# A change to a kernel

A Trainium2 kernel in raw Bass. Each change is traced through the code before it is run; then its result is given, and at the end why.

## The inputs

From the reference program:

~~~python
kernel_name = 'mk_conv_preact_d2_conv_nhwc384_r4_81de7d'
_drawn_inputs = setup_inputs
def setup_inputs(seed: int=0):
    np.random.seed(seed)
    _w = jnp.asarray
    def _rec_inputs():
        import jax
        import jax.numpy as jnp
        _gk = jax.random.key(seed)
        x = -0.0001476 + 0.9999 * jax.random.normal(jax.random.fold_in(_gk, 1), (32, 56, 56, 96), jnp.float32)
        return x
    x = _rec_inputs()
    def _L0_conv_setup():
        import jax, jax.numpy as jnp
        import numpy as np
        B, H, W, C = (32, 56, 56, 96)
        HEADS, K, PAD, STRIDE = (12, 3, 1, 2)
        KK = K * K
        key = jax.random.key(seed)
        ks = jax.random.split(key, 5)
        x = jax.random.normal(ks[0], (B, H, W, C), jnp.float32)
        W_v = jax.random.normal(ks[1], (C, C), jnp.float32) / np.float32(np.sqrt(C))
        W_a = jax.random.normal(ks[2], (C, KK * KK * HEADS), jnp.float32) / np.float32(np.sqrt(C))
        b_a = jnp.zeros((KK * KK * HEADS,), jnp.float32)
        W_o = jax.random.normal(ks[3], (C, C), jnp.float32) / np.float32(np.sqrt(C))
        b_o = jnp.zeros((C,), jnp.float32)
        return {'x': x, 'W_v': W_v, 'W_a': W_a, 'b_a': b_a, 'W_o': W_o, 'b_o': b_o}
    _L0_conv_all = _L0_conv_setup()
    _L0_conv_in = {k: v for k, v in _L0_conv_all.items() if k in ('W_v', 'W_a', 'b_a', 'W_o', 'b_o')}
    del _L0_conv_all
    def _L1_conv_setup():
        import jax, jax.numpy as jnp
        import numpy as np
        from jax import lax
        key = jax.random.key(seed)
        k1, k2 = jax.random.split(key)
        x = jax.random.normal(k1, (16, 28, 28, 96), dtype=jnp.float32)
        w = jax.random.normal(k2, (3, 3, 96, 1), dtype=jnp.float32)
        return {'x': x, 'w': w}
    _L1_conv_all = _L1_conv_setup()
    _L1_conv_in = {k: v for k, v in _L1_conv_all.items() if k in ('w',)}
    del _L1_conv_all
    return {'x': x, 'L0_conv_W_v': _L0_conv_in['W_v'], 'L0_conv_W_a': _L0_conv_in['W_a'], 'L0_conv_b_a': _L0_conv_in['b_a'], 'L0_conv_W_o': _L0_conv_in['W_o'], 'L0_conv_b_o': _L0_conv_in['b_o'], 'L1_conv_w': _L1_conv_in['w']}
def setup_inputs(seed=0):
    import zlib
    import numpy as np
    out = dict(_drawn_inputs(seed))
    spreads = {'L0_conv_b_a': (0.0, 0.58), 'L0_conv_b_o': (0.0, 0.1)}
    factors = {}
    for name, (base, spread) in spreads.items():
        noise = np.random.default_rng([zlib.crc32(name.encode()), seed]).standard_normal(out[name].shape)
        drawn = base * np.exp(spread * noise) if base else spread * noise
        out[name] = jnp.asarray(drawn.astype(out[name].dtype))
    for name, factor in factors.items():
        out[name] = (out[name] * factor).astype(out[name].dtype)
    return out
~~~

## The kernel

This version passes the check below.

~~~python
import concourse.bass as bass
from concourse import mybir
from contextlib import ExitStack
BATCH, SIDE, CH = 32, 56, 96
HEADS, DIM, TAPS = 12, 8, 3
GROUP = 3
WIN = SIDE // 2
GRID = WIN + 1
PIX = SIDE * SIDE
PAD_P = SIDE + 2
PAD_V = SIDE + 3
TP, TT = 112, PIX // 112
HALF = WIN // 2
UNIT = HALF * WIN
ROWS = (HALF + 1, HALF)
PIX0 = (0, SIDE // 2 - 1)
PIXN = (SIDE // 2 + 2, SIDE // 2 + 1)
V_ROWS = 2 * (HALF - 1) + 5
KK = TAPS * TAPS
QN = KK * HEADS
PN = TAPS * HEADS
CHUNK = 448
SCALE = float(DIM) ** -0.5
AXIS = {
    0: [(0, [(0, 1, 0)]), (1, [(0, 1, 1)]), (2, [(0, 1, 2)])],
    1: [(0, [(0, 2, 0)]), (1, [(0, 2, 1)]), (2, [(0, 2, 2), (1, 0, 0)]), (3, [(1, 0, 1)]), (4, [(1, 0, 2)])],
}
CLASSES = [(1, 1), (1, 0), (0, 1), (0, 0)]
TERMS = [(c, rv, cv, [(r, cols[0], TAPS if len(cols) == 2 else cols[0][1]) for r in rows])
         for c, (pr, pc) in enumerate(CLASSES) for rv, rows in AXIS[pr] for cv, cols in AXIS[pc]]
SLOTS = len(TERMS) // 2
LAST = [max(n for n, t in enumerate(TERMS) if t[0] == c) // 2 for c in range(4)]
BODY = 2 * SLOTS
LAG = 3
PRODUCTS = 4
V_CUTS = ((0, 8, 16, 23, 30), (0, 8, 15, 22, 29))
PARTS = 2
STACKED = PARTS * (TAPS + 1) * HEADS
SELS = TAPS + 1
PART_UP = 4096.0
V, LOG, IN, OUT, GA, GB = "values", "logits", "in", "out", "mean", "variance"
MAX, SUM, INV = "maximum", "sum", "inverse"
SUB, MUL, LOW = "less the maximum", "times the inverse", "second part"
EXP, UP, HIGH = "exponential", "scaled up", "first part"
AT = {
    "not pre": (0, 24, 28, 31, 34, 37, 41, 44, 47, 50, 53, 56),
    V: ((32, 33, 34, 35), (64, 64, 65, 66)),
    LOG: ((16, 17, 18, 19, 20, 21, 22, 23, 24), (42, 43, 45, 46, 48, 49, 51, 52, 54)),
    IN: (7, 8, 10, 10, 11, 11, 11),
    OUT: (57, 58, 59, 60, 61, 62, 63),
    GA: (12, 6),
    GB: (14, 10),
    "gn scale": (14, 10),
    "squares": (12, 6),
    "pooled": (12, 38),
    "pool normed": (14, 40),
    MAX: ((25, 26, 26, 27), (56, 57, 57, 58)),
    SUB: ((28, 29, 30, 31, 32, 33, 34, 35, 36), (59, 59, 60, 61, 62, 63, 64, 65, 66)),
    EXP: ((31, 34, 37), (62, 65, 67)),
    SUM: ((38, 39, 39, 40), (68, 69, 70, 71)),
    INV: ((41, 42), (72, 73)),
    UP: ((42,), (74,)),
    MUL: ((43, 43, 44, 45, 46, 47, 51, 52, 53), (75, 75, 76, 77, 78, 79, 83, 84, 85)),
    HIGH: ((46, 49, 53), (78, 81, 85)),
    LOW: ((48, 49, 50, 54, 55, 56, 57, 58, 59), (80, 81, 82, 86, 87, 88, 89, 90, 91)),
    "normed": (18, 36),
    "start x1": 4,
    "start acc": 3,
    "rimmed": 12,
    "taps": (*range(13, 25), *range(28, 38), *range(42, 56)),
}
PRE = [g for g in range(BODY)
       if TERMS[2 * (g % SLOTS)][0] == TERMS[2 * (g % SLOTS) + 1][0] and g not in AT["not pre"]]
assert len(AT["taps"]) == 4 * KK
def pieces(*kinds):
    return sorted([(at % BODY, at // BODY, kind, h, n) for kind in kinds for h in range(2)
                   for n, at in enumerate(AT[kind][h])], key=lambda p: p[0])
USES = sorted(pieces(V, LOG) + [(at, 0, kind, g, 0) for kind in (GA, GB) for g, at in enumerate(AT[kind])]
              + [(at, 0, kind, 0, n) for kind in (IN, OUT) for n, at in enumerate(AT[kind])], key=lambda p: p[0])
assert len(USES) % 2 == 0
SOFT = pieces(MAX, SUM, INV)
FINE = pieces(SUB, MUL, LOW)
SMOOTH = pieces(EXP, UP, HIGH)
def done(listed, home, *what):
    n = next(n for n, p in enumerate(listed) if p[2:] == what)
    return upto(len(listed), home + listed[n][1], n + 1)
def upto(per_body, i, n):
    return (i + 1) * per_body + n
def build_program(nc, x, W_v, W_a, b_a, W_o, b_o, w_conv, ident, group, select, out):
    F32, F16 = mybir.dt.float32, mybir.dt.float16
    ALU, ACT, AX = mybir.AluOpType, mybir.ActivationFunctionType, mybir.AxisListType
    ctx = ExitStack()
    with ctx:
        def sb(name, shape, dt=F32):
            return ctx.enter_context(nc.sbuf_tensor(name, shape, dt))
        def sem(name):
            return ctx.enter_context(nc.semaphore(name))
        idn = sb("idn", [TP, TP])
        grp = sb("grp", [CH, CH])
        sel = sb("sel", [STACKED, SELS, CH], F16)
        wv = sb("wv", [CH, CH])
        wo = sb("wo", [CH, CH])
        wa = sb("wa", [CH, KK, KK, HEADS])
        ba = sb("ba", [QN, KK])
        bo = sb("bo", [CH, 1])
        wc = sb("wc", [CH, KK])
        sg = sb("sg", [CH, KK])
        sg2 = sb("sg2", [CH, KK])
        half_neg = sb("half_neg", [CH, 1])
        eps = sb("eps", [CH, 1])
        quarter = sb("quarter", [CH, 1])
        tok_in = sb("tok_in", [TP, TT, CH])
        tok_out = sb("tok_out", [TP, 2, 4, CH])
        X0 = sb("X0", [CH, PIX])
        XN = sb("XN", [CH, PIXN[0], SIDE])
        X1 = sb("X1", [CH, SIDE, SIDE])
        ACC = sb("ACC", [CH, SIDE, SIDE])
        XP = sb("XP", [CH, PAD_P, PAD_P])
        VAL = [sb(f"VAL{h}", [CH, V_ROWS, PAD_V]) for h in range(2)]
        pc = sb("pc", [CH, PIXN[0], WIN])
        pooled = sb("pooled", [CH, ROWS[0], WIN])
        att = [sb(f"att{h}", [QN, KK, ROWS[h] * WIN]) for h in range(2)]
        top = [sb(f"top{h}", [QN, ROWS[h] * WIN]) for h in range(2)]
        parts = [sb(f"part{p}", [QN, KK, ROWS[0], GRID], F16) for p in range(PARTS)]
        stack = [sb(f"stack{h}", [STACKED, TAPS, KK, HALF + 1, GRID], F16) for h in range(2)]
        prod = sb("prod", [CH, PRODUCTS, 2, UNIT])
        sums = sb("sums", [CH, 2, 7])
        squares = sb("squares", [CH, 2, 2])
        spill = sb("spill", [CH, 7])
        nmean = sb("nmean", [CH, 2])
        gvar = sb("gvar", [CH, 2])
        gve = sb("gve", [CH, 2])
        rstd = sb("rstd", [CH, 2])
        rstd_4 = sb("rstd_4", [CH, 1])
        shift = sb("shift", [CH, 2])
        bc = [ctx.enter_context(nc.psum_tensor(f"bc{b}", [128, 2, 512], F32)) for b in range(2)]
        acc = [ctx.enter_context(nc.psum_tensor(f"acc{b}", [128, 512], F32)) for b in range(2)]
        side = [ctx.enter_context(nc.psum_tensor(f"side{b}", [128, 512], F32)) for b in range(2)]
        weights_in = sem("weights_in")
        weights_up = sem("weights_up")
        pads_zero = sem("pads_zero")
        bcast_full = sem("bcast_full")
        prod_ready = sem("prod_ready")
        summed = sem("summed")
        y_added = sem("y_added")
        side_full = sem("side_full")
        side_read = sem("side_read")
        xn_ready = sem("xn_ready")
        pool_step = sem("pool_step")
        pool_normed = sem("pool_normed")
        soft_step = sem("soft_step")
        fine_step = sem("fine_step")
        smooth_step = sem("smooth_step")
        pre_added = sem("pre_added")
        stacked = [sem(f"stacked{h}") for h in range(2)]
        gn_square = sem("gn_square")
        gn_scale = sem("gn_scale")
        acc_init = sem("acc_init")
        x1_init = sem("x1_init")
        xp_ready = sem("xp_ready")
        tapped = sem("tapped")
        x_in = sem("x_in")
        y_out = [sem(f"y_out{b}") for b in range(2)]
        N_W = 8 + KK
        N_PADS = 10
        RESTACK = 16 * 4 * PARTS * TAPS // 2
        x_v = x.rearrange("b h w c -> b (h w) c").rearrange("b (p t) c -> b p t c", t=TT)
        out_v = out.rearrange("b h w c -> b (h w) c").rearrange("b (p t) c -> b p t c", t=TT)
        X0t = X0[:, :].rearrange("c (p t) -> c t p", t=TT)
        ACCf = ACC[:, :, :].rearrange("c h w -> c (h w)")
        ACCt = ACCf.rearrange("c (p t) -> c t p", t=TT)
        X0i = X0[:, :].rearrange("c (h w) -> c h w", w=SIDE)
        wa_in = X1[:, :, :].rearrange("c h w -> c (h w)")[:, 0:KK * QN]
        def a4(h):
            return att[h][:, :, :].rearrange("r k (i j) -> r k i j", j=WIN)
        def use_on(use, s1, s2, cv):
            _, late, kind, which, _ = use
            if kind == OUT or (kind in (GA, GB) and which == 1):
                return cv
            return s2 if late else s1
        def chunks(kind, g):
            return 1 if g else (7 if kind == GA else 2)
        def store_no(i, k):
            return 16 * ((4 - k % 2) * (i - 1) + k // 2 + 1)
        def until(eng, sm, value):
            if not isinstance(value, int) or value > 0:
                eng.wait_ge(sm, value)
        def skip(eng, sm, n=1):
            eng.drain().then_inc(sm, n)
        def steps(eng, body):
            body(-1, True, False, False)
            body(0, True, True, False)
            with eng.Fori(1, BATCH - 1) as i:
                body(i, True, True, True)
            body(BATCH - 1, False, True, True)
            body(BATCH, False, False, True)
        block = ctx.enter_context(nc.Block())
        @block.sync
        def _(sp):
            for dst, src in ((idn[:, :], ident), (grp[:, :], group), (wv[:, :], W_v), (wo[:, :], W_o),
                             (bo[:, :], b_o.rearrange("(c o) -> c o", o=1)),
                             (wa_in, W_a)):
                sp.dma_start(dst, src).then_inc(weights_in, 16)
            sp.dma_start(tok_in[0:STACKED, 0:SELS, :], select).then_inc(weights_in, 16)
            ba_v = b_a.rearrange("(n q k) -> q n k", n=HEADS, q=KK)
            for q in range(KK):
                sp.dma_start(ba[q * HEADS:(q + 1) * HEADS, :], ba_v[q]).then_inc(weights_in, 16)
            sp.dma_start(wc[:, :], w_conv).then_inc(weights_in, 16)
            for b in range(2):
                sp.sem_inc(y_out[b], 16)
            sp.wait_ge(weights_up, 2)
            def restack(home, h):
                for p, (sm, pieces, last) in enumerate(((smooth_step, SMOOTH, (HIGH, h, 2)), (fine_step, FINE, (LOW, h, KK - 1)))):
                    until(sp, sm, done(pieces, home, *last))
                    for q in range(TAPS):
                        sp.dma_start(stack[h][p * PN:(p + 1) * PN, q, :, 0:ROWS[h], :],
                                     parts[p][q * PN:(q + 1) * PN, :, 0:ROWS[h], :]).then_inc(stacked[h], 16)
                        row = PARTS * PN + p * HEADS
                        n = ROWS[h] * GRID - 1
                        sp.dma_start(
                            stack[h][row:row + HEADS, q].rearrange("r (a b) i j -> r a b (i j)", b=TAPS)[:, :, 2, 0:n],
                            parts[p][q * PN:q * PN + HEADS].rearrange("r (a b) i j -> r a b (i j)", b=TAPS)[:, :, 0, 1:n + 1],
                        ).then_inc(stacked[h], 16)
            def body(i, s1, s2, cv):
                if s1:
                    until(sp, side_full, done(USES, i - 1, IN, 0, 6))
                    sp.dma_start(tok_in[:, :, :], x_v[i + 1]).then_inc(x_in, 16)
                if s2:
                    restack(i - 1, 1)
                if s1:
                    restack(i, 0)
            steps(sp, body)
            for b in range(2):
                sp.wait_ge(y_out[b], store_no(BATCH + 1, b))
        @block.gpsimd
        def _(pool):
            nc.gpsimd.memset(half_neg[:, :], -0.5).then_inc(pads_zero, 1)
            nc.gpsimd.memset(quarter[:, :], 0.25).then_inc(pads_zero, 1)
            nc.gpsimd.memset(eps[:, :], 1e-5).then_inc(pads_zero, 1)
            nc.gpsimd.memset(XP[:, :, :], 0.0).then_inc(pads_zero, 1)
            for h in range(2):
                nc.gpsimd.memset(VAL[h][:, :, :], 0.0).then_inc(pads_zero, 1)
                nc.gpsimd.memset(stack[h][:, :, :, :, :], 0.0).then_inc(pads_zero, 1)
            for p in range(PARTS):
                nc.gpsimd.memset(parts[p][:, :, :, :], 0.0).then_inc(pads_zero, 1)
            pool.wait_ge(pads_zero, N_PADS)
            def pooling(i, h):
                n = 0 if h == 0 else 2
                until(pool, side_read, done(USES, i, IN, 0, 6))
                until(pool, pool_step, upto(4, i, n))
                r0 = 2 * (HALF if h else 0)
                nr = 2 * min(ROWS[h], WIN)
                xv = X0i[:, r0:r0 + nr, :].rearrange("c r (w two) -> c r w two", two=2)
                nc.gpsimd.tensor_tensor(pc[:, 0:nr, :], xv[:, :, :, 0], xv[:, :, :, 1],
                                        ALU.add).then_inc(pool_step, 1)
                until(pool, pool_step, upto(4, i, n + 1))
                until(pool, side_full, done(USES, i if h else i - 1, LOG, 1 - h, KK - 1))
                pv = pc[:, 0:nr, :].rearrange("c (r two) w -> c r two w", two=2)
                nc.gpsimd.tensor_tensor(pooled[:, 0:ROWS[h], :], pv[:, :, 0, :], pv[:, :, 1, :],
                                        ALU.add).then_inc(pool_step, 1)
            def fine(home, what, h, k):
                if what == SUB:
                    if k == 0:
                        until(pool, soft_step, done(SOFT, home, MAX, h, 3))
                    nc.gpsimd.tensor_tensor(att[h][:, k, :], att[h][:, k, :], top[h][:, :],
                                            ALU.subtract).then_inc(fine_step, 1)
                elif what == MUL:
                    if k == 0:
                        until(pool, smooth_step, done(SMOOTH, home, UP, h, 0))
                    nc.gpsimd.tensor_tensor(att[h][:, k, :], att[h][:, k, :], top[h][:, :],
                                            ALU.mult).then_inc(fine_step, 1)
                else:
                    until(pool, smooth_step, done(SMOOTH, home, HIGH, h, k // 3))
                    nc.gpsimd.tensor_tensor(parts[1][:, k, 0:ROWS[h], 0:WIN], a4(h)[:, k], parts[0][:, k, 0:ROWS[h], 0:WIN],
                                            ALU.subtract).then_inc(fine_step, 1)
            def pre_add(i, g):
                until(pool, prod_ready, upto(BODY, i, g + 1))
                p = prod[:, g % PRODUCTS, :, :]
                nc.gpsimd.tensor_tensor(p[:, 0, :], p[:, 0, :], p[:, 1, :], ALU.add).then_inc(pre_added, 1)
            def norm_scale(i, g):
                n = 0 if g else 3
                c = slice(g, g + 1)
                until(pool, side_read, done(USES, i, GB, g, 0))
                nc.gpsimd.tensor_tensor(gve[:, c], eps[:, :], gvar[:, c], ALU.subtract).then_inc(gn_scale, 1)
                until(pool, gn_scale, upto(7, i, n + 1))
                nc.gpsimd.tensor_tensor(rstd[:, c], gve[:, c], half_neg[:, :], ALU.pow).then_inc(gn_scale, 1)
                until(pool, gn_scale, upto(7, i, n + 2))
                nc.gpsimd.tensor_tensor(shift[:, c], nmean[:, c], rstd[:, c], ALU.mult).then_inc(gn_scale, 1)
                if g == 0:
                    nc.gpsimd.tensor_tensor(rstd_4[:, :], rstd[:, c], quarter[:, :], ALU.mult).then_inc(gn_scale, 1)
            def body(i, s1, s2, cv):
                for g in range(BODY):
                    h, s = divmod(g, SLOTS)
                    for at, late, *what in FINE:
                        if at == g:
                            if s2 if late else s1:
                                fine(i - late, *what)
                            else:
                                skip(pool, fine_step)
                    for at, do, sm, n, which in ((AT["gn scale"][1], lambda: norm_scale(i, 1), gn_scale, 3, cv),
                                                 (AT["gn scale"][0], lambda: norm_scale(i, 0), gn_scale, 4, s1),
                                                 (AT["pooled"][0], lambda: pooling(i, 0), pool_step, 2, s1),
                                                 (AT["pooled"][1], lambda: pooling(i, 1), pool_step, 2, s1)):
                        if at == g:
                            if which:
                                do()
                            else:
                                skip(pool, sm, n)
                    if g in PRE:
                        if s2:
                            pre_add(i, g)
                        elif g == PRE[0]:
                            skip(pool, pre_added, len(PRE))
            steps(pool, body)
        @block.scalar
        def _(act):
            act.wait_ge(weights_in, 16 * N_W)
            act.wait_ge(pads_zero, N_PADS)
            def read_use(i, n, late, kind, which, k):
                bank = side[n % 2]
                until(act, side_full, upto(len(USES), i, n + 1))
                if kind == V:
                    h = which
                    r0, r1 = V_CUTS[h][k], V_CUTS[h][k + 1]
                    if k == 0:
                        until(act, prod_ready, upto(BODY, i, 0 if h else SLOTS))
                    top_row = 1 - h
                    ins = nc.scalar.activation(
                        VAL[h][:, top_row + r0:top_row + r1, 1:1 + SIDE],
                        bank[0:CH, 0:(r1 - r0) * SIDE].rearrange("c (r w) -> c r w", w=SIDE), ACT.Identity)
                elif kind == LOG:
                    h, cols = which, ROWS[which] * WIN
                    until(act, fine_step, done(FINE, i - 1, LOW, h, k))
                    ins = nc.scalar.activation(att[h][:, k, :], bank[0:QN, 0:cols],
                                               ACT.Identity, bias=ba[:, k:k + 1])
                elif kind == IN:
                    if k == 0:
                        until(act, x1_init, upto(1, i, 1))
                        until(act, pool_step, upto(4, i, 0))
                    ins = nc.scalar.activation(X0t[:, 4 * k:4 * k + 4, :],
                                               bank[0:CH, 0:4 * TP].rearrange("c (t p) -> c t p", t=4), ACT.Identity,
                                               accum_out=sums[:, 0, k:k + 1])
                elif kind == OUT:
                    act.wait_ge(y_out[k % 2], store_no(i, k))
                    ins = nc.scalar.activation(tok_out[:, k % 2, :, :],
                                               bank[0:TP, 0:4 * CH].rearrange("p (t c) -> p t c", t=4), ACT.Identity)
                else:
                    g = which
                    n_in = chunks(kind, g)
                    ins = nc.scalar.activation(spill[:, 0:n_in], bank[0:CH, 0:n_in], ACT.Identity,
                                               accum_out=(nmean if kind == GA else gvar)[:, g:g + 1])
                ins.then_inc(side_read, 1)
            def store(i, k):
                until(act, side_read, done(USES, i, OUT, 0, k))
                act.dma_start(out_v[i - 1, :, 4 * k:4 * k + 4, :], tok_out[:, k % 2, :, :]).then_inc(y_out[k % 2], 16)
            def smooth(home, what, h, n):
                if what == EXP:
                    a = att[h][:, 3 * n:3 * n + 3, :]
                    until(act, fine_step, done(FINE, home, SUB, h, 3 * n + 2))
                    ins = nc.scalar.activation(a, a, ACT.Exp, scale=SCALE)
                elif what == UP:
                    until(act, soft_step, done(SOFT, home, INV, h, 1))
                    ins = nc.scalar.activation(top[h][:, :], top[h][:, :], ACT.Identity, scale=PART_UP)
                else:
                    until(act, fine_step, done(FINE, home, MUL, h, 3 * n + 2))
                    if n == 0:
                        until(act, stacked[1 - h], RESTACK * (home + 1 + h))
                        until(act, bcast_full, upto(BODY, home, BODY if h else SLOTS))
                    ins = nc.scalar.activation(parts[0][:, 3 * n:3 * n + 3, 0:ROWS[h], 0:WIN], a4(h)[:, 3 * n:3 * n + 3],
                                               ACT.Identity)
                ins.then_inc(smooth_step, 1)
            def normed(i, h):
                if h == 0:
                    until(act, gn_scale, upto(7, i, 7))
                until(act, side_read, done(USES, i if h else i - 1, V, 1 - h, 3))
                rows = slice(PIX0[h], PIX0[h] + PIXN[h])
                nc.scalar.activation(XN[:, 0:PIXN[h], :], X0i[:, rows, :], ACT.Identity,
                                     bias=shift[:, 0:1], scale=rstd[:, 0:1]).then_inc(xn_ready, 1)
            def pool_norm(i, h):
                until(act, gn_scale, upto(7, i, 7))
                until(act, pool_step, upto(4, i, 2 * h + 2))
                p = pooled[:, 0:ROWS[h], :]
                nc.scalar.activation(p, p, ACT.Identity, bias=shift[:, 0:1],
                                     scale=rstd_4[:, :]).then_inc(pool_normed, 1)
            def start_acc(i):
                until(act, y_added, upto(8, i, 0))
                nc.scalar.activation(ACC[:, :, :], X1[:, :, :], ACT.Identity, accum_out=sums[:, 1, 0:1]).then_inc(acc_init, 1)
            def square_1(i):
                until(act, side_read, done(USES, i, GA, 1, 0))
                until(act, tapped, upto(36, i, 0))
                nc.scalar.activation(XP[:, 1:1 + SIDE, 1:1 + SIDE], ACC[:, :, :], ACT.Square, bias=nmean[:, 1:2],
                                     accum_out=squares[:, 1, 0:1]).then_inc(gn_square, 1)
            def square_0(i, n):
                if n == 0:
                    until(act, side_read, done(USES, i, GA, 0, 0))
                    until(act, side_read, done(USES, i - 1, V, 1, 3))
                else:
                    until(act, gn_square, upto(3, i, 2))
                rows = slice(n * WIN, (n + 1) * WIN)
                nc.scalar.activation(XN[:, 0:WIN, :], X0i[:, rows, :], ACT.Square, bias=nmean[:, 0:1],
                                     accum_out=squares[:, 0, n:n + 1]).then_inc(gn_square, 1)
            def start_x1(i):
                until(act, acc_init, upto(1, i, 1))
                until(act, side_read, done(USES, i - 1, IN, 0, 6))
                nc.scalar.activation(X1[:, :, :], X0i, ACT.Identity, bias=bo[:, 0:1]).then_inc(x1_init, 1)
            def rimmed(i):
                until(act, gn_scale, upto(7, i, 3))
                nc.scalar.activation(XP[:, 1:1 + SIDE, 1:1 + SIDE], ACC[:, :, :], ACT.Identity,
                                     bias=shift[:, 1:2], scale=rstd[:, 1:2]).then_inc(xp_ready, 1)
            def body(i, s1, s2, cv):
                more = [(at, smooth, (i - late, *what), smooth_step, s2 if late else s1) for at, late, *what in SMOOTH]
                more += [(AT["squares"][0], square_0, (i, n), gn_square, s1) for n in range(2)]
                more += [(AT["start acc"], start_acc, (i,), acc_init, cv), (AT["start x1"], start_x1, (i,), x1_init, s2),
                        (AT["squares"][1], square_1, (i,), gn_square, cv), (AT["rimmed"], rimmed, (i,), xp_ready, cv),
                        (AT["pool normed"][0], pool_norm, (i, 0), pool_normed, s1), (AT["pool normed"][1], pool_norm, (i, 1), pool_normed, s1)]
                more += [(AT["normed"][h], normed, (i, h), xn_ready, s1) for h in range(2)]
                for g in range(BODY):
                    for n, use in enumerate(USES):
                        if use[0] == g:
                            if use_on(use, s1, s2, cv):
                                read_use(i, n, *use[1:])
                            else:
                                skip(act, side_read)
                            if use[2] == OUT and cv:
                                store(i, use[4])
                    for at, do, what, sm, on in more:
                        if at == g:
                            if on:
                                do(*what)
                            else:
                                skip(act, sm)
            steps(act, body)
        @block.vector
        def _(dve):
            dve.wait_ge(weights_in, 16 * N_W)
            nc.vector.tensor_copy(wa[:, :, :, :], wa_in.rearrange("c (n q k) -> c k q n", n=HEADS, q=KK)).then_inc(
                weights_up, 1)
            nc.vector.tensor_copy(sel[:, :, :], tok_in[0:STACKED, 0:SELS, :]).then_inc(weights_up, 1)
            nc.vector.tensor_scalar(wc[:, :], wc[:, :], -1.0, 1.0, ALU.max, ALU.min).then_inc(weights_up, 1)
            dve.wait_ge(weights_up, 3)
            nc.vector.tensor_scalar(sg[:, :], wc[:, :], 0.0, None, ALU.is_gt).then_inc(weights_up, 1)
            nc.vector.tensor_scalar(sg2[:, :], wc[:, :], 0.0, None, ALU.is_lt).then_inc(weights_up, 1)
            dve.wait_ge(weights_up, 5)
            nc.vector.tensor_tensor(sg[:, :], sg[:, :], sg2[:, :], ALU.subtract).then_inc(weights_up, 1)
            dve.wait_ge(weights_up, 6)
            nc.vector.tensor_tensor(sg[:, :], sg[:, :], wc[:, :], ALU.subtract).then_inc(weights_up, 1)
            dve.wait_ge(weights_up, 7)
            nc.vector.tensor_tensor(sg[:, :], sg[:, :], wc[:, :], ALU.add).then_inc(weights_up, 1)
            dve.wait_ge(weights_up, 8)
            dve.wait_ge(pads_zero, N_PADS)
            def product(i, g):
                h, s = divmod(g, SLOTS)
                if s == 0:
                    until(dve, side_read, done(USES, i - 1, V, h, 3))
                (_, r0, c0, _), (_, r1, c1, _) = TERMS[2 * s:2 * s + 2]
                v0 = VAL[h][:, r0:r0 + 2 * HALF - 1:2, c0:c0 + 2 * WIN - 1:2]
                v = bass.AP(v0.tensor, v0.offset, [v0.ap[0], [(r1 - r0) * PAD_V + c1 - c0, 2], *v0.ap[1:]])
                until(dve, bcast_full, upto(BODY, i, g + 1))
                until(dve, summed, upto(BODY, i, g + 1 - PRODUCTS))
                b = bc[g % 2][0:CH, :, 0:UNIT].rearrange("c a (i j) -> c a i j", j=WIN)
                nc.vector.tensor_tensor(prod[:, g % PRODUCTS, :, :].rearrange("c a (i j) -> c a i j", j=WIN),
                                        b, v, ALU.mult).then_inc(prod_ready, 1)
            def add_class(i, h, c):
                until(dve, summed, upto(BODY, i, h * SLOTS + LAST[c] + 1))
                if h == 0 and c == 0:
                    until(dve, x1_init, upto(1, i, 1))
                pr, pq = CLASSES[c]
                r0 = 2 * HALF * h + pr
                xv = X1[:, r0:r0 + 2 * HALF - 1:2, pq:pq + 2 * WIN - 1:2]
                nc.vector.tensor_tensor(xv, acc[c % 2][0:CH, 0:UNIT].rearrange("c (i j) -> c i j", j=WIN), xv,
                                        ALU.add).then_inc(y_added, 1)
            def soft(home, what, h, n):
                w = ROWS[h] * WIN
                c = slice(n * w // 4, (n + 1) * w // 4)
                by_window = att[h][:, :, :].rearrange("r k n -> r n k")
                if what == MAX:
                    if n == 0:
                        until(dve, side_read, done(USES, home, LOG, h, KK - 1))
                        until(dve, fine_step, done(FINE, home - 1, MUL, h, KK - 1))
                    ins = nc.vector.tensor_reduce(top[h][:, c], by_window[:, c, :], AX.X, ALU.max)
                elif what == SUM:
                    if n == 0:
                        until(dve, smooth_step, done(SMOOTH, home, EXP, h, 2))
                    ins = nc.vector.tensor_reduce(top[h][:, c], by_window[:, c, :], AX.X, ALU.add)
                else:
                    c = slice(n * w // 2, (n + 1) * w // 2)
                    until(dve, soft_step, done(SOFT, home, SUM, h, 2 * n + 1))
                    ins = nc.vector.reciprocal(top[h][:, c], top[h][:, c])
                ins.then_inc(soft_step, 1)
            def tap(i, n):
                t, part = divmod(n, 4)
                ty, tx = divmod(t, TAPS)
                r0 = part * (SIDE // 4)
                if n == 0:
                    until(dve, xp_ready, upto(1, i, 1))
                until(dve, tapped, upto(36, i, n - 3))
                a = ACC[:, r0:r0 + SIDE // 4, :]
                nc.vector.scalar_tensor_tensor(a, XP[:, r0 + ty:r0 + ty + SIDE // 4, tx:tx + SIDE], sg[:, t:t + 1], a,
                                               ALU.mult, ALU.add).then_inc(tapped, 1)
            add_at = {min(LAST[c] + LAG + 1, SLOTS - 1): c for c in range(3)}
            def body(i, s1, s2, cv):
                plan = [(at, soft, (i - late, *what), soft_step, s2 if late else s1) for at, late, *what in SOFT]
                plan += [(at, tap, (i, n), tapped, cv) for n, at in enumerate(AT["taps"])]
                for g in range(BODY):
                    h, s = divmod(g, SLOTS)
                    if s2:
                        product(i, g)
                    elif s == 0 and s1:
                        skip(dve, prod_ready, SLOTS)
                        skip(dve, y_added, 4)
                    if s2 and s in add_at:
                        add_class(i, h, add_at[s])
                    if s == 2 and (s2 if h else cv):
                        add_class(i if h else i - 1, 1 - h, 3)
                    for at, do, what, sm, on in plan:
                        if at == g:
                            if on:
                                do(*what)
                            else:
                                skip(dve, sm)
            steps(dve, body)
        @block.tensor
        def _(pe):
            pe.wait_ge(weights_in, 16 * N_W)
            pe.wait_ge(weights_up, 2)
            pe.wait_ge(pads_zero, N_PADS)
            def fill_use(i, n, late, kind, which, k):
                bank = side[n % 2]
                until(pe, side_read, upto(len(USES), i, n - 1))
                if kind == V:
                    h = which
                    r0, r1 = V_CUTS[h][k], V_CUTS[h][k + 1]
                    if k == 0:
                        until(pe, xn_ready, upto(2, i - late, h + 1))
                    last = nc.tensor.matmul(bank[0:CH, 0:(r1 - r0) * SIDE], wv[:, :], XN[:, r0:r1, :],
                                            start=True, stop=True)
                elif kind == LOG:
                    h = which
                    if k == 0:
                        until(pe, pool_normed, upto(2, i, h + 1))
                    last = nc.tensor.matmul(bank[0:QN, 0:ROWS[h] * WIN], wa[:, k, :, :],
                                            pooled[:, 0:ROWS[h], :], start=True, stop=True)
                elif kind == IN:
                    if k == 0:
                        until(pe, x_in, 16 * (i + 2))
                    for t in range(4):
                        last = nc.tensor.transpose(bank[0:CH, t * TP:(t + 1) * TP], tok_in[:, 4 * k + t, :], idn[:, :])
                elif kind == OUT:
                    if k == 0:
                        until(pe, tapped, upto(36, i, 36))
                    for t in range(4):
                        last = nc.tensor.transpose(bank[0:TP, t * CH:(t + 1) * CH], ACCt[:, 4 * k + t, :],
                                                   idn[0:CH, 0:CH])
                else:
                    g = which
                    if kind == GB:
                        until(pe, gn_square, upto(3, i, 1 if g else 3))
                    elif g:
                        until(pe, acc_init, upto(1, i, 1))
                    else:
                        until(pe, side_read, done(USES, i, IN, 0, 6))
                    src = (sums if kind == GA else squares)[:, g, 0:chunks(kind, g)]
                    last = nc.tensor.matmul(bank[0:CH, 0:chunks(kind, g)], grp[:, :], src, start=True, stop=True)
                last.then_inc(side_full, 1)
            def broadcast(i, g):
                h, s = divmod(g, SLOTS)
                if s == 0:
                    until(pe, stacked[h], RESTACK * (i + 1))
                until(pe, prod_ready, upto(BODY, i, g - 1))
                for a in range(2):
                    _, _, _, who = TERMS[2 * s + a]
                    for n, ((si, qi, ki), (sj, qj, kj), which) in enumerate(who):
                        last = nc.tensor.matmul(
                            bc[g % 2][0:CH, a, 0:UNIT], sel[:, which, :],
                            stack[h][:, qi, ki * TAPS + kj, si:si + HALF, sj:sj + WIN],
                            start=(n == 0), stop=(n == len(who) - 1))
                last.then_inc(bcast_full, 1)
            def add_up(i, g):
                h, s = divmod(g, SLOTS)
                if g in PRE:
                    until(pe, pre_added, upto(len(PRE), i, PRE.index(g) + 1))
                else:
                    until(pe, prod_ready, upto(BODY, i, g + 1))
                for a in range(1 if g in PRE else 2):
                    t = 2 * s + a
                    c = TERMS[t][0]
                    first = t == 0 or TERMS[t - 1][0] != c
                    if first:
                        until(pe, y_added, upto(8, i, 4 * h + c - 1))
                    last = nc.tensor.matmul(acc[c % 2][0:CH, 0:UNIT], wo[:, :], prod[:, g % PRODUCTS, a, :],
                                            start=first, stop=s == LAST[c] and (g in PRE or t == 2 * s + 1 or TERMS[t + 1][0] != c))
                last.then_inc(summed, 1)
            def body(i, s1, s2, cv):
                for g in range(BODY):
                    h, s = divmod(g, SLOTS)
                    if s2:
                        broadcast(i, g)
                        if g >= LAG:
                            add_up(i, g - LAG)
                    elif s1 and s == 0:
                        skip(pe, bcast_full, SLOTS)
                        skip(pe, summed, SLOTS)
                    if g < LAG and cv:
                        add_up(i - 1, BODY + g - LAG)
                    for n, use in enumerate(USES):
                        if use[0] == g:
                            if use_on(use, s1, s2, cv):
                                fill_use(i, n, *use[1:])
                            else:
                                skip(pe, side_full)
            steps(pe, body)
_INS = ["x", "L0_conv_W_v", "L0_conv_W_a", "L0_conv_b_a", "L0_conv_W_o", "L0_conv_b_o", "L1_conv_w"]
def kernel(**inputs):
    import numpy as np
    from concourse import bacc
    from concourse.bass_utils import run_bass_kernel_spmd
    ident = np.eye(TP, dtype=np.float32)
    chan = np.arange(CH)
    group = np.where(chan[:, None] // GROUP == chan[None, :] // GROUP, np.float32(-1.0 / (GROUP * PIX)), np.float32(0.0))
    row = np.arange(STACKED)
    shifted = row >= PARTS * PN
    head = row % HEADS == chan[:, None] // DIM
    column = np.where(shifted, TAPS, row // HEADS % TAPS)
    fed = [column == q for q in range(TAPS)] + [(column == TAPS - 1) | shifted]
    select = np.ascontiguousarray((np.stack(fed)[:, None, :] & head[None]).transpose(2, 0, 1)) * np.float32(1 / PART_UP)
    nc = bacc.Bacc("TRN2", target_bir_lowering=False, num_devices=1)
    arrays, args = {}, []
    for name in _INS:
        arrays["in_" + name] = np.ascontiguousarray(inputs[name])
    arrays["in_L1_conv_w"] = np.ascontiguousarray(np.asarray(inputs["L1_conv_w"]).reshape(KK, CH).T)
    arrays["ident"], arrays["group"], arrays["select"] = ident, group, select
    for name, a in arrays.items():
        args.append(nc.dram_tensor(name, a.shape, mybir.dt.from_np(a.dtype), kind="ExternalInput").ap())
    args.append(nc.dram_tensor("out", (BATCH, SIDE, SIDE, CH), mybir.dt.float32, kind="ExternalOutput").ap())
    build_program(nc, *args)
    r = run_bass_kernel_spmd(nc, [arrays], core_ids=[0])
    return r.results[0]["out"]
~~~

## The check

Each version is built for the chip and then run in the instruction-level simulator with its race detector on. The run must end, and the outputs must be finite and agree with the reference within bounds. A version can fail by a data race, a semaphore race, a deadlock, NaN or inf, wrong values, a read of memory that it has not written, or a refusal by the build. The simulator fills memory that was never written with NaN and refuses most reads of bytes that still belong to an earlier tile.

## Change 1, to the kernel above

~~~diff
--- before.py
+++ after.py
@@ -66,12 +66,14 @@
     "normed": (18, 36),
     "start x1": 4,
     "start acc": 3,
-    "rimmed": 12,
-    "taps": (*range(13, 25), *range(28, 38), *range(42, 56)),
+    "rimmed": 11,
+    "centred": (12, 12, 13, 13),
+    "taps": (*range(15, 25), *range(29, 38), *range(43, 56)),
 }
 PRE = [g for g in range(BODY)
        if TERMS[2 * (g % SLOTS)][0] == TERMS[2 * (g % SLOTS) + 1][0] and g not in AT["not pre"]]
-assert len(AT["taps"]) == 4 * KK
+TAP_N = 4 * (KK - 1)
+assert len(AT["taps"]) == TAP_N
 def pieces(*kinds):
     return sorted([(at % BODY, at // BODY, kind, h, n) for kind in kinds for h in range(2)
                    for n, at in enumerate(AT[kind][h])], key=lambda p: p[0])
@@ -109,6 +111,8 @@
         half_neg = sb("half_neg", [CH, 1])
         eps = sb("eps", [CH, 1])
         quarter = sb("quarter", [CH, 1])
+        one = sb("one", [CH, 1])
+        centre = sb("centre", [CH, 3])
         tok_in = sb("tok_in", [TP, TT, CH])
         tok_out = sb("tok_out", [TP, 2, 4, CH])
         X0 = sb("X0", [CH, PIX])
@@ -158,11 +162,12 @@
         acc_init = sem("acc_init")
         x1_init = sem("x1_init")
         xp_ready = sem("xp_ready")
+        centred = sem("centred")
         tapped = sem("tapped")
         x_in = sem("x_in")
         y_out = [sem(f"y_out{b}") for b in range(2)]
         N_W = 8 + KK
-        N_PADS = 10
+        N_PADS = 11
         RESTACK = 16 * 4 * PARTS * TAPS // 2
         x_v = x.rearrange("b h w c -> b (h w) c").rearrange("b (p t) c -> b p t c", t=TT)
         out_v = out.rearrange("b h w c -> b (h w) c").rearrange("b (p t) c -> b p t c", t=TT)
@@ -236,6 +241,7 @@
         def _(pool):
             nc.gpsimd.memset(half_neg[:, :], -0.5).then_inc(pads_zero, 1)
             nc.gpsimd.memset(quarter[:, :], 0.25).then_inc(pads_zero, 1)
+            nc.gpsimd.memset(one[:, :], 1.0).then_inc(pads_zero, 1)
             nc.gpsimd.memset(eps[:, :], 1e-5).then_inc(pads_zero, 1)
             nc.gpsimd.memset(XP[:, :, :], 0.0).then_inc(pads_zero, 1)
             for h in range(2):
@@ -244,6 +250,7 @@
             for p in range(PARTS):
                 nc.gpsimd.memset(parts[p][:, :, :, :], 0.0).then_inc(pads_zero, 1)
             pool.wait_ge(pads_zero, N_PADS)
+            pool.wait_ge(weights_up, 8)
             def pooling(i, h):
                 n = 0 if h == 0 else 2
                 until(pool, side_read, done(USES, i, IN, 0, 6))
@@ -278,15 +285,21 @@
                 p = prod[:, g % PRODUCTS, :, :]
                 nc.gpsimd.tensor_tensor(p[:, 0, :], p[:, 0, :], p[:, 1, :], ALU.add).then_inc(pre_added, 1)
             def norm_scale(i, g):
-                n = 0 if g else 3
+                n = 0 if g else 6
                 c = slice(g, g + 1)
                 until(pool, side_read, done(USES, i, GB, g, 0))
                 nc.gpsimd.tensor_tensor(gve[:, c], eps[:, :], gvar[:, c], ALU.subtract).then_inc(gn_scale, 1)
-                until(pool, gn_scale, upto(7, i, n + 1))
+                until(pool, gn_scale, upto(10, i, n + 1))
                 nc.gpsimd.tensor_tensor(rstd[:, c], gve[:, c], half_neg[:, :], ALU.pow).then_inc(gn_scale, 1)
-                until(pool, gn_scale, upto(7, i, n + 2))
+                until(pool, gn_scale, upto(10, i, n + 2))
                 nc.gpsimd.tensor_tensor(shift[:, c], nmean[:, c], rstd[:, c], ALU.mult).then_inc(gn_scale, 1)
-                if g == 0:
+                if g:
+                    s = sg[:, KK // 2:KK // 2 + 1]
+                    nc.gpsimd.tensor_tensor(centre[:, 0:1], s, rstd[:, c], ALU.mult).then_inc(gn_scale, 1)
+                    until(pool, gn_scale, upto(10, i, n + 4))
+                    nc.gpsimd.tensor_tensor(centre[:, 1:2], centre[:, 0:1], one[:, :], ALU.add).then_inc(gn_scale, 1)
+                    nc.gpsimd.tensor_tensor(centre[:, 2:3], s, shift[:, c], ALU.mult).then_inc(gn_scale, 1)
+                else:
                     nc.gpsimd.tensor_tensor(rstd_4[:, :], rstd[:, c], quarter[:, :], ALU.mult).then_inc(gn_scale, 1)
             def body(i, s1, s2, cv):
                 for g in range(BODY):
@@ -297,7 +310,7 @@
                                 fine(i - late, *what)
                             else:
                                 skip(pool, fine_step)
-                    for at, do, sm, n, which in ((AT["gn scale"][1], lambda: norm_scale(i, 1), gn_scale, 3, cv),
+                    for at, do, sm, n, which in ((AT["gn scale"][1], lambda: norm_scale(i, 1), gn_scale, 6, cv),
                                                  (AT["gn scale"][0], lambda: norm_scale(i, 0), gn_scale, 4, s1),
                                                  (AT["pooled"][0], lambda: pooling(i, 0), pool_step, 2, s1),
                                                  (AT["pooled"][1], lambda: pooling(i, 1), pool_step, 2, s1)):
@@ -371,13 +384,13 @@
                 ins.then_inc(smooth_step, 1)
             def normed(i, h):
                 if h == 0:
-                    until(act, gn_scale, upto(7, i, 7))
+                    until(act, gn_scale, upto(10, i, 10))
                 until(act, side_read, done(USES, i if h else i - 1, V, 1 - h, 3))
                 rows = slice(PIX0[h], PIX0[h] + PIXN[h])
                 nc.scalar.activation(XN[:, 0:PIXN[h], :], X0i[:, rows, :], ACT.Identity,
                                      bias=shift[:, 0:1], scale=rstd[:, 0:1]).then_inc(xn_ready, 1)
             def pool_norm(i, h):
-                until(act, gn_scale, upto(7, i, 7))
+                until(act, gn_scale, upto(10, i, 10))
                 until(act, pool_step, upto(4, i, 2 * h + 2))
                 p = pooled[:, 0:ROWS[h], :]
                 nc.scalar.activation(p, p, ACT.Identity, bias=shift[:, 0:1],
@@ -387,7 +400,7 @@
                 nc.scalar.activation(ACC[:, :, :], X1[:, :, :], ACT.Identity, accum_out=sums[:, 1, 0:1]).then_inc(acc_init, 1)
             def square_1(i):
                 until(act, side_read, done(USES, i, GA, 1, 0))
-                until(act, tapped, upto(36, i, 0))
+                until(act, tapped, upto(TAP_N, i, 0))
                 nc.scalar.activation(XP[:, 1:1 + SIDE, 1:1 + SIDE], ACC[:, :, :], ACT.Square, bias=nmean[:, 1:2],
                                      accum_out=squares[:, 1, 0:1]).then_inc(gn_square, 1)
             def square_0(i, n):
@@ -404,14 +417,20 @@
                 until(act, side_read, done(USES, i - 1, IN, 0, 6))
                 nc.scalar.activation(X1[:, :, :], X0i, ACT.Identity, bias=bo[:, 0:1]).then_inc(x1_init, 1)
             def rimmed(i):
-                until(act, gn_scale, upto(7, i, 3))
+                until(act, gn_scale, upto(10, i, 3))
                 nc.scalar.activation(XP[:, 1:1 + SIDE, 1:1 + SIDE], ACC[:, :, :], ACT.Identity,
                                      bias=shift[:, 1:2], scale=rstd[:, 1:2]).then_inc(xp_ready, 1)
+            def centre_tap(i, part):
+                until(act, gn_scale, upto(10, i, 6))
+                until(act, xp_ready, upto(1, i, 1))
+                a = ACC[:, part * (SIDE // 4):(part + 1) * (SIDE // 4), :]
+                nc.scalar.activation(a, a, ACT.Identity, bias=centre[:, 2:3], scale=centre[:, 1:2]).then_inc(centred, 1)
             def body(i, s1, s2, cv):
                 more = [(at, smooth, (i - late, *what), smooth_step, s2 if late else s1) for at, late, *what in SMOOTH]
                 more += [(AT["squares"][0], square_0, (i, n), gn_square, s1) for n in range(2)]
                 more += [(AT["start acc"], start_acc, (i,), acc_init, cv), (AT["start x1"], start_x1, (i,), x1_init, s2),
-                        (AT["squares"][1], square_1, (i,), gn_square, cv), (AT["rimmed"], rimmed, (i,), xp_ready, cv),
+                        (AT["squares"][1], square_1, (i,), gn_square, cv), *((at, centre_tap, (i, n), centred, cv) for n, at in enumerate(AT["centred"])),
+                         (AT["rimmed"], rimmed, (i,), xp_ready, cv),
                         (AT["pool normed"][0], pool_norm, (i, 0), pool_normed, s1), (AT["pool normed"][1], pool_norm, (i, 1), pool_normed, s1)]
                 more += [(AT["normed"][h], normed, (i, h), xn_ready, s1) for h in range(2)]
                 for g in range(BODY):
@@ -489,11 +508,15 @@
                 ins.then_inc(soft_step, 1)
             def tap(i, n):
                 t, part = divmod(n, 4)
+                t += t >= KK // 2
                 ty, tx = divmod(t, TAPS)
                 r0 = part * (SIDE // 4)
                 if n == 0:
                     until(dve, xp_ready, upto(1, i, 1))
-                until(dve, tapped, upto(36, i, n - 3))
+                if n < 4:
+                    until(dve, centred, upto(4, i, n + 1))
+                else:
+                    until(dve, tapped, upto(TAP_N, i, n - 3))
                 a = ACC[:, r0:r0 + SIDE // 4, :]
                 nc.vector.scalar_tensor_tensor(a, XP[:, r0 + ty:r0 + ty + SIDE // 4, tx:tx + SIDE], sg[:, t:t + 1], a,
                                                ALU.mult, ALU.add).then_inc(tapped, 1)
@@ -547,7 +570,7 @@
                         last = nc.tensor.transpose(bank[0:CH, t * TP:(t + 1) * TP], tok_in[:, 4 * k + t, :], idn[:, :])
                 elif kind == OUT:
                     if k == 0:
-                        until(pe, tapped, upto(36, i, 36))
+                        until(pe, tapped, upto(TAP_N, i, TAP_N))
                     for t in range(4):
                         last = nc.tensor.transpose(bank[0:TP, t * CH:(t + 1) * CH], ACCt[:, 4 * k + t, :],
                                                    idn[0:CH, 0:CH])
~~~

### Trace

1. The diff, hunk by hunk.
 - `AT`: `"rimmed"` moves from 12 to 11, `"centred"` is new at 12, 12, 13, 13, and `"taps"` shrinks from 36 to 32 entries.
 - `TAP_N = 4 * (KK - 1)` = 32, with its assert.
 - Buffers `one` [CH,1] and `centre` [CH,3], semaphore `centred`, and `N_PADS` 10 to 11.
 - Pool: memset of `one`, and a wait `weights_up` >= 8.
 - `norm_scale`: `gn_scale` goes from 7 to 10 per body; g=1 adds three tensor_tensor writes to `centre`. The skip count goes from 3 to 6.
 - ScalarE: `normed`, `pool_norm`, `square_1` and `rimmed` are renumbered. `centre_tap` is new and works in place on a quarter of `ACC`; four `more` entries are added.
 - VectorE `tap`: index 4 is skipped, and the first four wait on `centred`.
 - TensorE `OUT`: waits for `TAP_N`.

2. Arithmetic. The removed tap is t=4, (ty,tx)=(1,1). It read XP[r0+1.., 1..], which is rstd·ACC + shift, and added sg4 times that to ACC. The new form is ACC·(1 + sg4·rstd) + sg4·shift. `centre[:,0:1]` = s·rstd, `centre[:,1:2]` = that + one, `centre[:,2:3]` = s·shift, used as `scale=centre[:,1:2]`, `bias=centre[:,2:3]`. ScalarE computes func(scale·in + bias), so the two agree up to rounding. `s = sg[:, 4:5]` is the same column the old tap used.

3. Tap indices. `divmod(n, 4)` gives t = 0..7, and `t += t >= 4` gives 0,1,2,3,5,6,7,8. n=15 is t=3 part 3; n=16 is t=5 part 0; n=31 is t=8 part 3. All eight remaining taps cover all four parts.

4. Counts in the tables. Taps: range(15,25) is 10, range(29,38) is 9, range(43,56) is 13, sum 32. TERMS has 25+15+15+9 = 64 entries, so SLOTS = 32 and BODY = 64. The last tap sits at 55, before OUT at 57.

5. `pads_zero`: half_neg, quarter, one, eps, XP make 5, VAL and stack add 4, parts add 2, giving 11 = `N_PADS`.

6. `weights_up` on Pool. VectorE's increments are wa, sel, wc (3), sg, sg2 (5), then 6, 7, 8. They need only `weights_in`, fed by sync DMAs issued before sync's own wait. VectorE waits for `pads_zero` after reaching 8, and Pool issues its memsets before waiting for 8. No cycle exists, and `sg` is final before Pool reads it.

7. `gn_scale` numbering. Position 10 runs g=1: gve 1, rstd 2, shift 3, centre0 4, centre1 5, centre2 6. Position 14 runs g=0 with n=6: gve 7, rstd 8, shift 9, rstd_4 10. Skips are 6 and 4. Body -1 (s1 on, cv off) gives 6 + 4 = 10; body 0 the same; bodies 1..31 do 10; body 31 has s1 off, so 6 + skip 4; body 32 likewise. Base (i+1)·10 holds throughout.

8. Pool hazards inside g=1. centre0 reads rstd, and the wait for n+2 stands before the shift instruction, so rstd is complete. centre1 reads centre0 and centre2 reads shift; both follow the wait for n+4. In g=0 the waits are 7 and 8 (n+1, n+2), matching its increments.

9. Can the `rimmed` wait for 3 be met by the wrong increment, since centre0 can now be in flight beside shift? Both are on Pool. The Trainium skill's GPSIMD reference says an instruction completes only when all eight cores are done, and each core starts N+1 after its share of N. So shift's completion cannot come after centre0's, and value 3 implies shift is complete. Count 4 cannot arrive without it.

10. `centred` counts: four entries in `more`, each one increment or one skip, per body. Body -1 and body 0 skip, giving 8 before body 1. `upto(4, 1, 1)` = 9 is met by the first real part, and 12 by part 3. At i=32, `upto(4, 32, 4)` = 136 = 34 bodies·4.

11. `ACC` overwritten before its other readers finish? `rimmed` reads all of ACC; `centre_tap` waits `xp_ready` `upto(1, i, 1)`, its completion. `square_1` reads ACC; its `gn_square` is waited by GB on TensorE, whose bank is read into `gvar`, which Pool waits for before `gn_scale` 1. `centre_tap` waits for 6, hence is behind it. The statistics matmul reads `sums`, not ACC. Parts are rows 0-13, 14-27, 28-41, 42-55, disjoint.

12. Taps against centring. Tap 0 waits `xp_ready` and `centred` +1; tap 1 waits +2; tap 3 waits +4. Each touches only its own ACC quarter. Tap 4 (part 0) waits `tapped` +1, tap 0 complete; tap n waits n-3, the previous tap of the same part. The removed `tapped` waits for n<4 referred to the preceding body. Those taps are behind OUT's wait `upto(TAP_N, i, TAP_N)`, the side bank reads, and then `start_acc`, `rimmed` and `centred`.

13. XP. Taps read it; the next writer is `square_1`, which waits `tapped` `upto(TAP_N, i, 0)` = 32(i+1), all of the preceding body. `centre_tap` does not touch XP. Nothing writes it between `rimmed` and the taps.

14. Reuse of `centre`. Pool's next g=1 pass waits for `side_read` of that body's GB. Beyond ScalarE's strict FIFO, a full chain exists: `centred` to taps to `tapped` to OUT fill to `side_full` to ScalarE's reads to `side_read`. The rewrite cannot overlap the reads.

15. Deadlock from the earlier `rimmed`? ScalarE at 11 reads its three IN uses, then waits for Pool's work at 10. Pool at 10 needs GB's `side_read`, done by ScalarE at 10, and earlier pre_adds, which need products and broadcasts up to 9. UP for h=1 (74 mod 64 = 10) is on ScalarE at 10 and needs INV at 8 and 9 on VectorE. Pool's MUL at 11 needs that UP. TensorE at 11 needs `pre_added` and `prod_ready` of earlier slots. `centre_tap` at 12 follows `square_0` in the list; `square_0` needs GA at 12, which needs IN reads at 11. Tap 0 at 15 needs ScalarE at 12. Every edge points to an earlier slot.

16. List order: `centre_tap` precedes `rimmed` in `more`, but the loop compares `at == g`, so 11 runs before 12.

17. Operands and space. The Pool operands are [96,1] fp32 in SBUF, like the existing `rstd_4` instruction; none is in PSUM. The activation takes [96,1] pointer bias and scale and runs in place with equal patterns. SBUF adds up to about 205.6 KB (decimal) of the about 208 KiB usable; the growth is 16 bytes, or 64 if each is rounded up.

18. Weighing. Nothing fails on the printed lines. The riskiest new access is the in-place write of ACC by `centre_tap`, closed by `until(act, xp_ready, upto(1, i, 1))` before it and `until(dve, centred, upto(4, i, n + 1))` after it. The forecast is that the version passes.

Verdict before the run: it passes the check (chance of passing: 93 in 100).

### Result

The version passed the check.

## Why change 1 passed

A near version deadlocked:

~~~text
DeadlockException: Deadlock detected!
simulate(): machine quiescent with 14 timeline(s) still parked — deadlock:
  Core 0: DVE waits for PE, PE waits for DVE.
  The program has branches, so an instruction said to be still to come may never run.
  Core 0: DVE is stuck at I-2987 (EventSemaphore, just before kernel.py:480): bcast_full (Sem103) is 186 and must be >= 187. PE I-3994 (Matmult, kernel.py:596) adds 1 on each pass of its loop, and PE is stuck in that loop at I-4745; 127 more instructions would add to it.
[cut]
~~~

From that version to this one:

~~~diff
--- before.py
+++ after.py
@@ -571,5 +571,5 @@
                 elif kind == OUT:
                     if k == 0:
-                        until(pe, tapped, upto(TAP_N, i, 36))
+                        until(pe, tapped, upto(TAP_N, i, TAP_N))
                     for t in range(4):
                         last = nc.tensor.transpose(bank[0:TP, t * CH:(t + 1) * CH], ACCt[:, 4 * k + t, :],
~~~

The easiest place to break was the count of taps. Each body now adds 32 to `tapped`, since `TAP_N = 4 * (KK - 1)`, so every wait on it must use 32 as the stride, and the wait for a whole body's taps must use 32 as the limit. The line that keeps it right is `until(pe, tapped, upto(TAP_N, i, TAP_N))`, which at i=1 asks for 64+32 = 96. The last tap, at slot 55, supplies that before OUT starts at 57.

The near version asked for `upto(TAP_N, i, 36)`, which is 100 at i=1. The last four of those come only from body 2's taps. The message fits: 187 = 64·2+59 is product(1, 58), and 186 shows that broadcast 57 was issued and done. Likely PE then parked at OUT in slot 57 (the message names only I-4745), so VectorE never got broadcast 58 and never reached body 2. The rule comes from the code's own counts.

The new in-place write of ACC is held by `until(act, xp_ready, upto(1, i, 1))` on one side and `until(dve, centred, upto(4, i, n + 1))` on the other. The 1·ACC + sg4·(rstd·ACC + shift) algebra equals the removed tap up to rounding. The simulator's pass says nothing about the chip (not run).

The trace in hindsight. The forecast was right. Steps 4, 12 and 13 carry the tap count, and steps 11 and 12 the ACC order; they are sound. Step 1 notes that OUT "waits for `TAP_N`" and step 4 puts the last tap at 55 before OUT at 57, but no step forms the value 96 that decides against the near version's 100. Step 15 is false in "Every edge points to an earlier slot": `norm_scale(i, 1)` at 10 needs GB read at 10, and `square_0` at 12 needs GA at 12. Those are same-slot edges, without a cycle. The result settles the step 15 deadlock doubt and the step 9 `gn_scale` doubt for the simulator only.

To carry over. When a change alters how many increments a loop body gives a semaphore, recompute every wait on it, both stride and limit, and check that the value asked for is reached before the waiting engine blocks the ones that would supply more.
